# A change to a kernel

A Trainium2 kernel in raw Bass. Each change is traced through the code before it is run; then its result is given, and at the end why.

## The inputs

From the reference program:

~~~python
kernel_name = 'mk_decoder_preln_d2_seqx_r4_7f8960'
~~~

The reference program's inputs, by name, type and shape:

~~~text
x: float32 [16, 512, 256]
ctx_1024: float32 [16, 64, 256]
fside_BxSxS2_0: float32 [16, 512, 64]
mask_BxSxS2_bf1: bool [16, 512, 64]
mask_BxSxS2_ik1: int32 [16, 512, 64]
L0_attn_norm_w: float32 [256]
L0_attn_A_w: float32 [256, 256]
L0_attn_A_b: float32 [256]
L0_attn_B_w: float32 [256, 256]
L0_attn_C_w: float32 [256, 256]
L0_attn_D_w: float32 [256, 256]
L0_attn_out_w: float32 [256, 256]
L0_attn_out_b: float32 [256]
L0_xattn_Wq: float32 [256, 256]
L0_xattn_bq: float32 [256]
L0_xattn_Wk: float32 [256, 256]
L0_xattn_bk: float32 [256]
L0_xattn_Wv: float32 [256, 256]
L0_xattn_bv: float32 [256]
L0_xattn_Wo: float32 [256, 256]
L0_xattn_bo: float32 [256]
L0_ffn_W: float32 [256, 256]
L0_ffn_b: float32 [256]
L0_ffn_V_r: float32 [256, 32]
L0_ffn_C: float32 [256, 32]
L1_attn_W_ih: float32 [80, 256]
L1_attn_W_hh: float32 [80, 20]
L1_attn_b_ih: float32 [80]
L1_attn_b_hh: float32 [80]
L1_attn_W_mu: float32 [3, 20]
L1_attn_b_mu: float32 [3]
L1_attn_W_sig: float32 [1, 20]
L1_attn_b_sig: float32 [1]
L1_xattn_wq_k: float32 [256, 256]
L1_xattn_wq_b: float32 [256]
L1_xattn_wk_k: float32 [256, 256]
L1_xattn_wk_b: float32 [256]
L1_xattn_wv_k: float32 [256, 256]
L1_xattn_wv_b: float32 [256]
L1_xattn_wo_k: float32 [256, 256]
L1_xattn_wo_b: float32 [256]
L1_ffn_w_router: float32 [8, 256]
L1_ffn_w_fc: float32 [8, 128, 256]
L1_ffn_w_proj: float32 [8, 256, 128]
~~~

## The kernel

This version passes the check below. Parts that the changes do not touch are left out, as marked.

~~~python
from contextlib import ExitStack
import concourse.bass as bass
from concourse import mybir
ALU = mybir.AluOpType
ACT = mybir.ActivationFunctionType
F32 = mybir.dt.float32
BF16 = mybir.dt.bfloat16
AX_X = mybir.AxisListType.X
P = 128
B, S, D = 16, 512, 256
SK, H = 64, 16
GB = 4
NC_, NG = S // P, B // GB
NT = GB * P
NH = D // P
NP = H // 2
HD = D // H
PE_ = 20
NE = 8
STEPS = P // NG
EPS = 1e-5
FMAX = 3.4028234663852886e38
VW = 2 * HD + 2
LAYER0_UNITS = (12, 4)
def bodies(stage):
    return NG // 2 if stage < 2 else NG
def lane_unit(lane, stage, r):
    if stage < 2:
        return 0, stage, 2 * r + lane, 2 * stage + r, 2 * stage + r
    if lane == 0:
        return 0, stage, r, NG * (stage - 1) + r, NG * (stage - 1) + r
    return 1, stage - 2, r, NG * (stage - 2) + r, NG * (stage - 2) + LAYER0_UNITS[1] + r
def chunks_done(lane, c):
    return 2 * min(c + 1, 2) + (NG * max(c - 1, 0) if lane == 0 else 0)
LANES = [[lane_unit(lane, stage, r) for stage in range(NC_ + 2) if lane or stage < NC_ for r in range(bodies(stage))]
         for lane in range(2)]
class LayerNorm:
    def __init__(self, lane, sb, sem):
        name, self.first = f"ln{lane}", LAYER0_UNITS[lane]
        self.stats, self.mv = sb(f"{name}_stats", [P, GB, 6]), sb(f"{name}_mv", [P, GB, 2])
        self.ve, self.rstd = sb(f"{name}_ve", [P, 2, GB]), sb(f"{name}_rstd", [P, 2, GB])
        self.tmp = sb(f"{name}_tmp", [P, 4, GB])
        self.small, self.inv, self.normed = sem(f"{name}_small"), sem(f"{name}_inv"), sem(f"{name}_normed")
        self.turned, self.landed = sem(f"{name}_turned"), sem(f"{name}_landed")
    def before(self, layer, n, k):
        return 4 * n + k if layer == 0 else 4 * self.first + 2 * n + k - 4
    def before_small(self, layer, n, k):
        return 26 * n + (0, 11, 16, 21)[k] if layer == 0 else 26 * self.first + 10 * n + 5 * (k - 4)
    def before_roots(self, layer, n, k):
        return 5 * n + (0, 2, 3, 4)[k] if layer == 0 else 5 * self.first + 2 * n + k - 4
class Scan:
    def __init__(self, lane, sem):
        self.x_load, self.base_ready, self.p_ready = sem(f"x_load{lane}"), sem(f"base_ready{lane}"), sem(f"p_ready{lane}")
        self.t_act, self.u_ready, self.a_ready = sem(f"t_act{lane}"), sem(f"u_ready{lane}"), sem(f"a_ready{lane}")
        self.s_carry, self.c_ready, self.s_scan = sem(f"s_carry{lane}"), sem(f"c_ready{lane}"), sem(f"s_scan{lane}")
        self.g_ready, self.y_ready, self.x1_ready = sem(f"g_ready{lane}"), sem(f"y_ready{lane}"), sem(f"x1_ready{lane}")
        self.f_proj, self.f_base, self.x3_ready = sem(f"f_proj{lane}"), sem(f"f_base{lane}"), sem(f"x3_ready{lane}")
        self.xg_pe, self.xg_ready = sem(f"xg_pe{lane}"), sem(f"xg_ready{lane}")
        self.x3_store, self.xln_store = sem(f"x3_store{lane}"), sem(f"xln_store{lane}")
class Attention:
    def __init__(self, name, sem):
        self.q, self.q_ready, self.kbd = sem(f"{name}_q"), sem(f"{name}_q_ready"), sem(f"{name}_kbd")
        self.scores, self.masked, self.top = sem(f"{name}_scores"), sem(f"{name}_masked"), sem(f"{name}_top")
        self.shifted, self.exped, self.summed = sem(f"{name}_shifted"), sem(f"{name}_exped"), sem(f"{name}_summed")
        self.gated, self.turned, self.exT = sem(f"{name}_gated"), sem(f"{name}_turned"), sem(f"{name}_exT")
        self.pv, self.inv, self.o = sem(f"{name}_pv"), sem(f"{name}_inv"), sem(f"{name}_o")
        self.o_turned, self.oT, self.proj = sem(f"{name}_o_turned"), sem(f"{name}_oT"), sem(f"{name}_proj")
        self.base, self.done, self.v_load = sem(f"{name}_base"), sem(f"{name}_done"), sem(f"{name}_v_load")
        self.m_load, self.neg = sem(f"{name}_m_load"), sem(f"{name}_neg")
class Tiles:
    def __init__(self, name, sb):
        self.xres, self.xnat = sb(f"{name}_xres", [P, GB, D]), sb(f"{name}_xnat", [P, GB, D])
        self.xT, self.qT = sb(f"{name}_xT", [P, NH, NT]), sb(f"{name}_qT", [P, NH, NT])
        self.kg = sb(f"{name}_kg", [P, NH, GB, SK])
        self.kbd = [sb(f"{name}_kbd{i}", [P, NH, NE, SK]) for i in range(2)]
        self.vg = sb(f"{name}_vg", [P, GB, NP * VW])
        self.scratch = sb(f"{name}_scratch", [P, 3 * NH * GB * (P + 1)])
        self.ex = [self.scratch[:, i * H * SK:(i + 1) * H * SK].rearrange("p (a k) -> p a k", a=H) for i in range(2)]
        self.exT = self.scratch[:, 2 * H * SK:3 * H * SK].rearrange("p (j a t) -> p j a t", j=2, a=4)
        self.mx, self.sums, self.rs = sb(f"{name}_mx", [P, 4, NE]), sb(f"{name}_sums", [P, 4, NE]), sb(f"{name}_rs", [P, 4, NE])
        self.neg = sb(f"{name}_neg", [P, GB, SK])
def positive(value):
    return not (isinstance(value, int) and value <= 0)
def norm_steps(k, after, rms=False):
    steps = [("dve", "stat", 2 * k + h, 0.9, after[h:h + 1]) for h in range(2)]
    steps += [("pool", "root", k, 1.0, [("stat", 2 * k + 1)])]
    if rms:
        steps += [("dve", "rms", 0, 0.6, [("root", k)]), ("pool", "root", 9, 1.0, [("rms", 0)])]
    steps += [("dve", "norm", 2 * k + h, 0.65, [("root", 9 if rms else k)]) for h in range(2)]
    steps += [("pe", "turn", 2 * k + h, 0.45, [("norm", 2 * k + h)]) for h in range(2)]
    steps += [("act", "land", 2 * k + h, 0.5, [("turn", 2 * k + 1)]) for h in range(2)]
    return steps
def attention_steps(l, k):
    steps = [("pe", "query", h, 1.7, [("land", 2 * k + 1)]) for h in range(2)]
    steps += [("act", "qland", h, 0.6, [("query", h)]) for h in range(2)]
    steps += [("dve", "neg", 0, 0.2, [])]
    for u in range(2 * GB):
        steps += [
            ("pool", "keys", u, 1.0, [("score", u - 4)]),
            ("pe", "score", u, 0.85, [("qland", u % 2), ("keys", u), ("mask", u - 2)]),
            ("dve", "mask", u, 0.6, [("score", u), ("neg", 0), ("pturn", u - 4)]),
            ("dve", "max", u, 0.6, [("mask", u)]),
            ("pool", "shift", u, 1.0, [("max", u)]),
            ("act", "exp", u, 0.5, [("shift", u)])]
        if l == 1:
            steps += [("dve", "sums", u, 0.85, [("exp", u), ("o", u - 4)]), ("pool", "gate", u, 1.22, [("sums", u)])]
        steps += [
            ("pe", "pturn", u, 0.45, [("gate" if l else "exp", u), ("pland" if l else "o", u - 1)]),
            ("act", "pland", u, 0.5, [("pturn", u), ("pv", u - 2)]),
            ("pe", "pv", u, 0.8, [("pland", u), ("o", u - 1)]),
            ("dve", "o", u, 0.2 if l else 0.45, [("pv", u)] + ([("sums", u)] if l else []))]
    steps += [("pool", "orow", 0, 2.3, [("shift", 7)])]
    steps += [("pe", "oturn", h, 0.45, [("o", 4 * h + 3), ("mask", 7)]) for h in range(2)]
    steps += [("act", "oland", h, 0.5, [("oturn", 1)]) for h in range(2)]
    steps += [("pe", "proj", h, 1.75, [("oland", 1)]) for h in range(2)]
    steps += [("dve", "add", h, 0.65, [("proj", h), ("orow", 0)]) for h in range(2)]
    return steps
def layer0_steps():
    steps = norm_steps(0, [], rms=True)
    steps += [("dve", "base", 0, 1.4, [("rms", 0)]), ("pool", "brow", 0, 2.3, [("base", 0)]),
              ("sp", "loadx", 0, 0.1, [("base", 0), ("norm", 1)]), ("dve", "carryin", 0, 0.3, [])]
    before = [[], [], [], [("tanh", 0)], [("u", 0)], [("tanh", 1)], [("tanh", 2)], [("tanh", 3)]]
    for m in range(NH):
        for j in range(4):
            steps += [("pe", "product", 4 * m + j, 1.7, [("land", 1)] + before[4 * m + j])]
            if j != 1:
                steps += [("act", "tanh", 3 * m + max(j - 1, 0), 0.5, [("product", 4 * m + j)])]
        steps += [("dve", "u", m, 0.65, [("tanh", 3 * m), ("product", 4 * m + 1)]), ("dve", "a", m, 0.4, [("tanh", 3 * m + 1)])]
    steps += [("dve", "scan", 0, 1.15, [("a", 1), ("u", 1), ("carryin", 0)]), ("dve", "gated", 0, 1.3, [("scan", 0), ("tanh", 5)])]
    steps += [("pe", "out", h, 1.75, [("gated", 0)]) for h in range(2)]
    steps += [("dve", "x1", h, 0.65, [("out", h), ("brow", 0)]) for h in range(2)]
    steps += norm_steps(1, [("x1", 0), ("x1", 1)]) + attention_steps(0, 1)
    steps += [("sp", "loadc", 0, 0.1, [("pv", 7)])]
    steps += norm_steps(2, [("add", 0), ("add", 1)])
    steps += [("pool", "frow", 0, 2.3, [("norm", 5)])]
    steps += [("pe", "ffn", h, 1.75, [("land", 5)]) for h in range(2)]
    steps += [("dve", "x3", h, 0.65, [("ffn", h), ("frow", 0)]) for h in range(2)]
    steps += norm_steps(3, [("x3", 0), ("x3", 1)])
    steps += [("sp", "store", 0, 0.1, [("norm", 7)]),
              ("pe", "gatein", 0, 1.7, [("land", 7)]), ("act", "gatein", 1, 0.6, [("gatein", 0)])]
    return steps
def layer1_steps(c):
    steps = [("sp", "loadx3", 0, 0.1, []), ("pe", "rows", 0, 0.85, []), ("act", "rows", 1, 0.5, [("rows", 0)]),
             ("dve", "rows", 2, 3.3, [("rows", 0)]), ("dve", "rows", 3, 2.3, [("rows", 2), ("rows", 1)])]
    for i in range(c + 1):
        steps += [
            ("pe", "pos", i, 0.85, [("rows", 3), ("square", i - 1)]),
            ("act", "square", i, 0.5, [("pos", i), ("ctx", i - 2)]),
            ("act", "weight", i, 0.55, [("square", i)]),
            ("pool", "weight2", i, 1.25 if i < c else 2.6, [("weight", i)]),
            ("pe", "ctx", i, 2.6, [("weight2", i)])]
        if i >= 2:
            steps += [("sp", "history", i, 0.1, [("ctx", i - 2)])]
    steps += [("dve", "size", 0, 0.1, [("ctx", c)]), ("pool", "root", 8, 1.0, [("size", 0)])]
    steps += [("dve", "x4", h, 0.85, [("root", 8)]) for h in range(2)]
    steps += [("sp", "history", 9, 0.1, [("ctx", c)])]
    steps += norm_steps(4, [("x4", 0), ("x4", 1)]) + attention_steps(1, 4)
    steps += [("sp", "loadc", 0, 0.1, [("gate", 7), ("pv", 7)])]
    steps += norm_steps(5, [("add", 0), ("add", 1)])
    steps += [("pe", "router", 0, 2.4, [("land", 11)]), ("dve", "router", 1, 0.4, [("router", 0)]),
              ("act", "router", 2, 0.15, [("router", 1)]), ("dve", "router", 3, 0.5, [("router", 2)]),
              ("pe", "router", 4, 0.5, [("router", 3)]), ("act", "router", 5, 0.5, [("router", 4)])]
    for e in range(NE):
        steps += [
            ("pe", "hidden", e, 1.7, [("router", 5), ("kept", e - 2)]),
            ("act", "relu", e, 0.5, [("hidden", e), ("squared", e - 2)]),
            ("dve", "leaky", e, 0.65, [("relu", e)]),
            ("pe", "select", e, 0.25, [("leaky", e)]),
            ("dve", "kept", e, 0.65, [("select", e)]),
            ("act", "squared", e, 0.55, [("kept", e), ("expert", e - 2)]),
            ("pe", "expert", e, 1.75, [("squared", e)])]
    steps += [("dve", "x6", h, 0.65, [("expert", NE - 1)]) for h in range(2)]
    steps += [("sp", "store", 0, 0.1, [("x6", 1)])]
    return steps
def lstm_steps(count):
    steps = [("pool", "slots", k, 0.55, [("gates", 8 * k - 13)]) for k in range(count // 8)]
    for s in range(count):
        steps += [("pe", "gates", s, 0.15, [("state", s - 1), ("slots", s // 8)]), ("act", "tanh", s, 0.15, [("gates", s)]),
                  ("dve", "cell", s, 0.35, [("tanh", s)]), ("act", "tcell", s, 0.15, [("cell", s)]),
                  ("dve", "state", s, 0.35 if s % 8 < 7 else 0.75, [("tcell", s)])]
    return steps
HOPS = {"pe": 0.22, "act": 0.2, "dve": 0.18, "pool": 0.1, "sp": 0.2}
PACE = {0: (0.0, 4.0, 0.4), 1: (96.0, 16.0, 0.6), 2: (120.0, 0.0, 0.3), 3: (136.0, 0.0, 0.25), 4: (124.0, -22.0, 0.15),
        5: (0.0, 0.0, 0.15)}
HALVED = ("product", "query", "out", "proj", "ffn", "hidden", "expert", "gated", "base")
IDLE, FILL, WARM = 0.3, 0.9, (0, 4, 5)
def planned(stage):
    recurrence, (spread, lead, window) = P // bodies(stage), PACE[stage]
    streams = {0: layer0_steps() if stage < NC_ else [], 1: layer1_steps(stage - 2) if stage >= 2 else layer0_steps(),
               2: lstm_steps(recurrence) if 1 <= stage <= NC_ else []}
    steps, after, last = {}, {}, {}
    for stream, found in streams.items():
        for engine, family, index, takes, needs in found:
            needs = [(stream, x[0], 2 * x[1] + 1 if x[0] in HALVED else x[1]) for x in needs if x[1] >= 0]
            halves = 2 if family in HALVED else 1
            for index in range(halves * index, halves * index + halves):
                key = (stream, family, index)
                if (stream, engine, family) in last:
                    needs = needs + [last[stream, engine, family]]
                last[stream, engine, family] = key
                steps[key] = (engine, takes / halves, needs)
    for key, (_, _, needs) in steps.items():
        for x in needs:
            after.setdefault(x, []).append(key)
    rest = {}
    def remaining(key):
        if key not in rest:
            rest[key] = steps[key][1] + HOPS[steps[key][0]] + max([remaining(x) for x in after.get(key, [])], default=0.0)
        return rest[key]
    start, end, free, order = {}, {}, {}, []
    waiting = set(steps)
    while waiting:
        best = None
        for key in waiting:
            engine, takes, needs = steps[key]
            if any(x in waiting for x in needs):
                continue
            ready = max([end[x] + (HOPS[steps[x][0]] if steps[x][0] != engine else 0.1) for x in needs], default=0.0)
            rank = remaining(key) + lead * key[0]
            if key[0] == 2:
                ready = max(ready, spread * key[2] / recurrence) if key[1] == "gates" else ready
                rank += 1000.0
            begin = max(ready, free.get(engine, 0.0))
            offer = (round(begin / window), -rank, begin, key)
            if best is None or offer < best:
                best = offer
        key = best[3]
        engine, takes, _ = steps[key]
        start[key], end[key] = best[2], best[2] + takes
        free[engine] = end[key]
        waiting.remove(key)
        order.append((engine, *key))
    kept, last = [], 0.0
    for who, *key in order:
        key = tuple(key)
        if who == "pe":
            gap = start[key] - last
            if gap > IDLE and stage in WARM:
                kept += [("pe", 3, "warm", i) for i in range(int(gap * FILL / 0.22))]
            last = end[key]
        kept.append((who, *key))
    return kept
PLANS = {stage: planned(stage) for stage in range(6)}
def positions(c, g):
    return sum(range(1, c + 1)) * NG + (c + 1) * g
def run_stages(engine, name, step, lstm_step):
    def body(stage, r):
        for who, stream, family, index in PLANS[stage]:
            if who == name and stream == 2:
                c, per_body = stage - 1, P // bodies(stage)
                lstm_step(family, index, c, per_body * r, P * c + per_body * r, P * c // 8 + per_body // 8 * r)
            elif who == name and family == "warm":
                step(0, stage, family, index, 0, 0, 0, 0)
            elif who == name:
                layer, c, g, n, m = lane_unit(stream, stage, r)
                step(stream, layer, family, index, c, g, n, m)
    for stage in range(NC_ + 2):
        first = 1 if stage <= 2 else 0
        if first:
            body(stage, 0)
        with engine.Fori(first, bodies(stage)) as r:
            body(stage, r)
def decoder_program(nc, a, out):
    ctx = ExitStack()
    with ctx:
        def sb(name, shape, dt=F32):
            return ctx.enter_context(nc.sbuf_tensor(name, shape, dt))
        def ps(name, shape, dt=F32):
            return ctx.enter_context(nc.psum_tensor(name, shape, dt))
        def sem(name):
            return ctx.enter_context(nc.semaphore(name))
        x3_dram = nc.dram_tensor("x3_dram", [B, S, D], F32, kind="Internal").ap()
        xln_dram = nc.dram_tensor("xln_dram", [B, S, D], F32, kind="Internal").ap()
        k_dram = nc.dram_tensor("k_dram", [2, P, NH, B, SK], F32, kind="Internal").ap()
        v_dram = nc.dram_tensor("v_dram", [2, B, P, NP * VW], F32, kind="Internal").ap()
        ident = sb("ident", [P, P])
        tri = sb("tri", [P, P])
        headmask = sb("headmask", [P, NE])
        rank = sb("rank", [P, NE])
        neghalf = sb("neghalf", [P, GB])
        sel = sb("sel", [NE, NE, P], BF16)
        posl = sb("posl", [64, NC_, P])
        jrow = sb("jrow", [1, 2, S])
        wA = sb("wA", [P, NH, D])
# ... lines 285 to 307 left out
        R = sb("R", [P, B, 3 * P])
# ... lines 309 to 339 left out
        KT = [tiles[l].scratch[:, 0:NH * B * SK].rearrange("p (h b k) -> p h b k", h=NH, b=B) for l in range(2)]
        p0 = ps("p0", [P, 3 * NT])
        p1 = ps("p1", [P, 4 * NT])
# ... lines 343 to 357 left out
        l_in, l_pe, l_tanh, l_u, l_c, l_tc, l_h, l_t, l_out = (
            sem(n) for n in ("l_in", "l_pe", "l_tanh", "l_u", "l_c", "l_tc", "l_h", "l_t", "l_out"))
        x3_load, z_pe, z_small, z_exp, u_rows, pos_pe, pos_sq, pos_w, pos_m, pos_w2, ctx_pe, n_a, n_b, x4_ready = (
            sem(n) for n in ("x3_load", "z_pe", "z_small", "z_exp", "u_rows",
                             "pos_pe", "pos_sq", "pos_w", "pos_m", "pos_w2", "ctx_pe", "n_a", "n_b", "x4_ready"))
        r_pe, r_small, r_exp, r_oh, oh_pe, oh_ev, fc_pe, sel_pe, fc_relu, fc_sum, fc_mask, fc_sq, moe_pe, x6_ready, o_store = (
            sem(n) for n in ("r_pe", "r_small", "r_exp", "r_oh", "oh_pe", "oh_ev", "fc_pe", "sel_pe",
                             "fc_relu", "fc_sum", "fc_mask", "fc_sq", "moe_pe", "x6_ready", "o_store"))
        halves = lambda w: w.rearrange("(h p) n -> p h n", p=P)
        unit = lambda t, c, g: t[bass.ds(GB * g, GB), c * P:(c + 1) * P, :].rearrange("b t d -> t b d")
        NLOAD = 0
# ... lines 369 to 399 left out
        NLOAD = 16 * (len(loads) + len(late_loads))
        block = ctx.enter_context(nc.Block())
        @block.sync
        def _(sp):
# ... lines 404 to 420 left out
            def load_x(lane, c, g, n):
                l0 = scans[lane]
                if n:
                    sp.wait_ge(l0.base_ready, n)
                    sp.wait_ge(ln[lane].normed, 2 * ln[lane].before(0, n, 0) - 6)
                sp.dma_start(xin[lane], unit(a["x"], c, g)).then_inc(l0.x_load, 16)
            def load_context(lane, layer, c, g, m):
                t, w = at[lane], tiles[lane]
                if m:
                    sp.wait_ge(t.kbd, 2 * GB * m)
                    sp.wait_ge(t.pv, 2 * GB * m)
                    sp.wait_ge(t.neg, m)
                    if layer == 1 and m > LAYER0_UNITS[lane]:
                        sp.wait_ge(t.gated, 2 * GB * (m - LAYER0_UNITS[lane]))
                sp.dma_start(w.vg[:, :, :], v_dram[layer, bass.ds(GB * g, GB), :, :].rearrange("b p n -> p b n")
                             ).then_inc(t.v_load, 16)
                sp.dma_start(w.kg[:, :, :, :], k_dram[layer, :, :, bass.ds(GB * g, GB), :]).then_inc(t.m_load, 16)
                if layer == 0:
                    sp.dma_start(mask8[lane][:, :, :], unit(a["mask0"], c, g)).then_inc(t.m_load, 16)
                else:
                    sp.dma_start(mask32[:, :, :], unit(a["mask1"], c, g)).then_inc(t.m_load, 16)
                    sp.dma_start(gp[:, :, :], unit(a["fside"], c, g)).then_inc(t.m_load, 16)
            def load_history(i, c, g, n):
                used = positions(c, g) + (i - 1 if i >= 2 else 0)
                for lane in range(2):
                    sp.wait_ge(scans[lane].xln_store, 16 * chunks_done(lane, c))
                if n == 0:
                    sp.wait_ge(scans[1].base_ready, LAYER0_UNITS[1])
                    sp.wait_ge(ln[1].normed, 2 * ln[1].before(1, 0, 4))
                if positive(used):
                    sp.wait_ge(ctx_pe, used)
                sp.dma_start(xln[:, i % 2, :, :], unit(xln_dram, i, g)).then_inc(xln_load[i % 2], 16)
            def sp_step(lane, layer, family, index, c, g, n, m):
                l0 = scans[lane]
                later = LANES[lane][m + 1] if m + 1 < len(LANES[lane]) else None
                if family == "store" and layer == 0:
                    sp.wait_ge(ln[lane].normed, 2 * ln[lane].before(0, n, 4))
                    sp.dma_start(unit(xln_dram, c, g), tiles[lane].xnat[:, :, :]).then_inc(l0.xln_store, 16)
                    sp.dma_start(unit(x3_dram, c, g), tiles[lane].xres[:, :, :]).then_inc(l0.x3_store, 16)
                elif family == "store":
                    sp.wait_ge(x6_ready, 2 * n + 2)
                    sp.dma_start(unit(out, c, g), tiles[1].xres[:, :, :]).then_inc(o_store, 16)
                elif family == "loadx3":
                    if positive(n):
                        sp.wait_ge(o_store, 16 * n)
                    for k in range(2):
                        sp.wait_ge(scans[k].x3_store, 16 * (LAYER0_UNITS[k] if k else chunks_done(k, c)))
                    sp.dma_start(tiles[1].xres[:, :, :], unit(x3_dram, c, g)).then_inc(x3_load, 16)
                elif family == "history" and index < NC_:
                    load_history(index, c, g, n)
                elif later is None:
                    return
                elif family == "loadx" and later[0] == 0:
                    load_x(lane, *later[1:4])
                elif family == "loadc":
                    load_context(lane, later[0], later[1], later[2], m + 1)
                else:
                    for i in range(min(2, later[1] + 1)):
                        load_history(i, *later[1:4])
            for lane in range(2):
                load_x(lane, 0, lane, 0)
                load_context(lane, 0, 0, lane, 0)
            for stage in range(NC_ + 2):
                for r in range(bodies(stage)):
                    for who, lane, family, index in PLANS[stage]:
                        if who == "sp":
                            layer, c, g, n, m = lane_unit(lane, stage, r)
                            sp_step(lane, layer, family, index, c, g, n, m)
            sp.wait_ge(o_store, 16 * NC_ * NG)
        @block.tensor
        def _(pe):
            pe.wait_ge(w_load, NLOAD)
            for h in range(NH):
                i = pe.matmul(banks[0][0][:, h * D:(h + 1) * D], once[0:32, 3, h * P:(h + 1) * P], once[0:32, 2, :],
                              start=True, stop=True)
            i.then_inc(wf_pe, 1)
            n = 0
            for l in range(2):
                for m in range(NH):
                    for j in range(2):
# ... lines 501 to 520 left out
            def turn(l, h, src, done):
                for m in range(NH):
                    for b in (2 * h, 2 * h + 1):
                        i = pe.transpose(banks[l][m][:, b * P:(b + 1) * P], src[:, b, m * P:(m + 1) * P], ident[:, :])
                i.then_inc(done, 1)
            def project(l, b, x, w, done):
                for k in range(NH):
                    i = pe.matmul(pairs[l][:, b * D:(b + 1) * D], x[:, k, b * P:(b + 1) * P], w[:, k, :],
                                  start=(k == 0), stop=(k == NH - 1))
                if b % 2:
                    i.then_inc(done, 1)
            def attention_step(l, layer, family, i_, n, m):
# ... lines 533 to 552 left out
                u, (b, j), N = i_, divmod(i_, 2), 2 * GB * m + i_
                if family == "score":
                    if u < 2:
                        pe.wait_ge(t.q_ready, 2 * m + u + 1)
# ... lines 557 to 559 left out
                    pe.matmul(banks[l][j], w.qT[:, j, b * P:(b + 1) * P],
                              w.kbd[b % 2][:, j, :, :].rearrange("p a k -> p (a k)"), start=True, stop=True
                              ).then_inc(t.scores, 1)
                elif family == "pturn":
                    if layer == 0:
                        pe.wait_ge(t.exped, N + 1)
                    else:
                        pe.wait_ge(t.gated, 2 * GB * n + i_ + 1)
                    if u and l == 0:
                        pe.wait_ge(t.o, N)
                    elif u:
# ... lines 571 to 575 left out
                elif family == "pv":
# ... lines 577 to 581 left out
                    for p in range(4):
                        q = 4 * j + p
                        i = pe.matmul(o_bank[l][:, q * VW:(q + 1) * VW], w.exT[:, j, p, :], w.vg[:, b, q * VW:(q + 1) * VW],
                                      start=True, stop=True)
                    i.then_inc(t.pv, 1)
            def pe_lstm(family, s, c, time, k, pieces):
                if s % 8 == 0:
                    pe.wait_ge(l_in, pieces + s // 8 + 1)
                pe.wait_ge(l_t, k + s + 1)
                pe.matmul(pg[0:B, 0:80], slots[:, s % STEPS, :], wcat[:, :], start=True, stop=True).then_inc(l_pe, 1)
            def pe_step(lane, layer, family, i_, c, g, n, m):
                l0 = scans[lane]
                if family in ("query", "score", "pturn", "pv", "oturn", "proj"):
                    attention_step(lane, layer, family, i_, n, m)
                elif family == "warm":
                    pe.matmul(pg[:, :] if layer == 0 else banks[0][0], warm[:, 0:P], warm[:, :], start=True, stop=True)
                elif family == "turn":
                    k, h = divmod(i_, 2)
                    pe.wait_ge(ln[lane].normed, 2 * ln[lane].before(layer, n, k) + h + 1)
                    turn(lane, h, tiles[lane].xnat, ln[lane].turned)
                elif family == "product":
# ... lines 603 to 606 left out
                    elif i_ == 0:
                        pe.wait_ge(ln[lane].landed, 2 * ln[lane].before(0, n, 0) + 2)
                        if positive(n):
                            pe.wait_ge(l0.xg_ready, n)
                    elif i_ == 4:
# ... lines 612 to 618 left out
                    if k:
                        i.then_inc(l0.p_ready, 1)
                elif family == "out":
                    pe.wait_ge(l0.g_ready, n + 1)
                    project(lane, i_, tiles[lane].qT, wOut, l0.y_ready)
                elif family == "ffn":
                    pe.wait_ge(ln[lane].landed, 2 * ln[lane].before(0, n, 2) + 2)
                    project(lane, i_, tiles[lane].xT, wF, l0.f_proj)
                elif family == "gatein":
                    pe.wait_ge(ln[lane].landed, 2 * ln[lane].before(0, n, 3) + 2)
                    for k in range(NH):
                        i = pe.matmul(banks[lane][2][0:96, :], wih[:, k, :], tiles[lane].xT[:, k, :], start=(k == 0), stop=(k == NH - 1))
                    i.then_inc(l0.xg_pe, 1)
                elif family == "rows":
                    pe.wait_ge(l_out, 4 * NG * (c + 1))
                    pe.matmul(qc, wms[:, :], R[:, bass.ds(GB * g, GB), (c % 3) * P:(c % 3 + 1) * P],
                              start=True, stop=True).then_inc(z_pe, 1)
                elif family == "pos":
                    if i_ == 0:
                        pe.wait_ge(u_rows, 2 * n + 2)
                    else:
                        pe.wait_ge(pos_sq, positions(c, g) + i_)
                    pe.matmul(qb, posl[:, i_, :], urow[:, :], start=True, stop=True).then_inc(pos_pe, 1)
                elif family == "ctx":
                    pe.wait_ge(pos_w2, positions(c, g) + i_ + 1)
                    even, odd = c // 2 + 1, (c + 1) // 2
                    loaded = [sum(k // 2 + 1 for k in range(c)) * NG + even * g,
                              sum((k + 1) // 2 for k in range(c)) * NG + odd * g][i_ % 2] + i_ // 2 + 1
                    pe.wait_ge(xln_load[i_ % 2], 16 * loaded)
                    for b in range(GB):
                        pe.matmul(pairs[1][:, b * D:(b + 1) * D], wT[i_ % 2][:, b * P:(b + 1) * P], xln[:, i_ % 2, b, :],
                                  start=(i_ == 0 and b % 2 == 0), stop=(i_ == c), skip_group_check=True)
                    for b in range(GB):
                        i = pe.matmul(qc[:, b:b + 1], wsq[i_ % 2][:, b * P:(b + 1) * P], ones[:, :],
                                      start=(i_ == 0 and b == 0), stop=(i_ == c), skip_group_check=True)
                    i.then_inc(ctx_pe, 1)
                elif family == "router" and i_ == 0:
                    pe.wait_ge(ln[lane].landed, 2 * ln[lane].before(1, n, 5) + 2)
                    for b in range(GB):
                        for k in range(NH):
# ... lines 659 to 666 left out
                elif family == "hidden":
                    i_, k = divmod(i_, 2)
                    if k == 0 and i_ == 0:
                        pe.wait_ge(oh_ev, n + 1)
                    elif k == 0 and i_ >= 2:
                        pe.wait_ge(fc_mask, NE * n + i_ - 1)
                    i = pe.matmul(banks[1][2 + i_ % 2], wfc[:, k, i_ * P:(i_ + 1) * P], tiles[1].xT[:, k, :],
# ... lines 674 to 676 left out
                elif family == "select":
                    pe.wait_ge(fc_sum, NE * n + i_ + 1)
                    pe.matmul(banks[1][2 + i_ % 2], sel[:, i_, :], ohT[:, :], start=True, stop=True).then_inc(sel_pe, 1)
                elif family == "expert":
                    i_, half = divmod(i_, 2)
                    if half == 0:
                        pe.wait_ge(fc_sq, NE * n + i_ + 1)
                    for b in (2 * half, 2 * half + 1):
                        i = pe.matmul(pairs[1][:, b * D:(b + 1) * D], hq[i_ % 2][:, b * P:(b + 1) * P], wpj[:, i_, :],
                                      start=(i_ == 0 and b % 2 == 0), stop=(i_ == NE - 1), skip_group_check=True)
                    if half:
                        i.then_inc(moe_pe, 1)
            run_stages(pe, "pe", pe_step, pe_lstm)
        @block.scalar
        def _(act):
# ... lines 692 to 702 left out
            def act_lstm(family, s, c, time, k, pieces):
                if family == "tanh":
                    act.wait_ge(l_pe, k + s + 1)
                    act.activation(gates[:, 0:80], pg[0:B, 0:80], ACT.Tanh).then_inc(l_tanh, 1)
                else:
                    act.wait_ge(l_c, k + s + 1)
                    act.activation(tcell[:, :], gates[:, 80:100], ACT.Tanh, scale=0.5).then_inc(l_tc, 1)
            def act_step(lane, layer, family, i_, c, g, n, m):
# ... lines 711 to 746 left out
                elif family == "gatein":
                    act.wait_ge(l0.xg_pe, n + 1)
                    if c == 3:
                        act.wait_ge(z_pe, NG)
                    act.activation(R[0:96, bass.ds(GB * g, GB), (c % 3) * P:(c % 3 + 1) * P],
                                   banks[lane][2][0:96, :].rearrange("p (b t) -> p b t", b=GB), ACT.Identity,
                                   bias=biasG[:, 0:1]).then_inc(l0.xg_ready, 1)
                elif family == "rows":
                    act.wait_ge(z_pe, n + 1)
                    act.activation(zrow[:, 0, :], qc[96:97, :], ACT.Exp, scale=-1.0).then_inc(z_exp, 1)
                elif family == "square":
                    act.wait_ge(pos_pe, positions(c, g) + i_ + 1)
                    if i_ >= 2:
                        act.wait_ge(ctx_pe, positions(c, g) + i_ - 1)
                    act.activation(wT[i_ % 2][:, :], qb, ACT.Square).then_inc(pos_sq, 1)
                elif family == "weight":
                    act.wait_ge(pos_sq, positions(c, g) + i_ + 1)
                    act.activation(wT[i_ % 2][:, :], wT[i_ % 2][:, :], ACT.Exp, scale=-1.0).then_inc(pos_w, 1)
                elif family == "router" and i_ == 2:
                    act.wait_ge(r_small, 4 * n + 2)
                    act.activation(lg[:, 1, :, :], lg[:, 0, :, :], ACT.Exp).then_inc(r_exp, 1)
# ... lines 768 to 782 left out
        def _(dve):
# ... lines 784 to 841 left out
            def statistics(s, h, small, src):
                for b in (2 * h, 2 * h + 1):
                    i = dve.bn_stats(s.stats[:, b, :], src[:, b, :])
                i.then_inc(s.small, 1)
                dve.wait_ge(s.small, small + 2 * h + 1)
                dve.memset(s.tmp[:, 0, h:h + 1], 0.0)
                for b in (2 * h, 2 * h + 1):
                    i = dve.bn_aggr(s.mv[:, b, :], s.stats[:, b, :])
                i.then_inc(s.small, 1)
                if h:
                    dve.wait_ge(s.small, small + 4)
                    dve.tensor_scalar(s.ve[:, 0, :], s.mv[:, :, 1], EPS, None, ALU.add).then_inc(s.small, 1)
            def rms(s, small, roots):
                dve.wait_ge(s.inv, roots + 1)
                dve.tensor_tensor(s.tmp[:, 0, :], s.rstd[:, 0, :], s.rstd[:, 0, :], ALU.mult).then_inc(s.small, 1)
                dve.wait_ge(s.small, small + 6)
                dve.tensor_tensor(s.tmp[:, 1, :], s.tmp[:, 0, :], s.mv[:, :, 1], ALU.mult).then_inc(s.small, 1)
                dve.wait_ge(s.small, small + 7)
                dve.tensor_scalar(s.ve[:, 1, :], s.tmp[:, 1, :], EPS, None, ALU.add).then_inc(s.small, 1)
                dve.tensor_tensor(s.tmp[:, 2, :], s.mv[:, :, 0], s.rstd[:, 0, :], ALU.mult).then_inc(s.small, 1)
                dve.tensor_scalar(s.tmp[:, 0, :], s.rstd[:, 0, :], 1.0, None, ALU.add).then_inc(s.small, 1)
            def normalise(s, h, scale, src, dst):
                for b in (2 * h, 2 * h + 1):
                    i = dve.tensor_scalar(dst[:, b, :], src[:, b, :], s.mv[:, b, 0:1], scale[:, b:b + 1],
                                          ALU.subtract, ALU.mult)
                i.then_inc(s.normed, 1)
            def add_product(l, h, done):
                x = tiles[l].xres[:, 2 * h:2 * h + 2, :]
                dve.tensor_tensor(x, banks[l][h].rearrange("p (b d) -> p b d", b=2), x, ALU.add).then_inc(done, 1)
            def attention_step(l, layer, family, i_, n, m):
# ... lines 872 to 874 left out
                if family == "neg":
                    if layer == 0:
                        dve.wait_ge(t.m_load, 32 * n + 32)
                        dve.tensor_scalar(w.neg[:, :, :], mask8[l][:, :, :], 1.0, FMAX, ALU.subtract, ALU.mult).then_inc(t.neg, 1)
                    else:
                        dve.wait_ge(t.m_load, 32 * LAYER0_UNITS[l] + 48 * n + 48)
                        dve.tensor_scalar(w.neg[:, :, :], mask32[:, :, :], 1.0, 1e9, ALU.subtract, ALU.mult).then_inc(t.neg, 1)
                elif family == "mask":
                    if u == 0:
                        dve.wait_ge(t.neg, m + 1)
                    if u >= 4:
                        dve.wait_ge(t.turned, N - 3)
                    dve.wait_ge(t.scores, N + 1)
                    dve.tensor_tensor(w.ex[b % 2][:, heads, :], banks[l][j].rearrange("p (a k) -> p a k", a=NE),
                                      w.neg[:, b:b + 1, :].broadcast_to([P, NE, SK]), ALU.add).then_inc(t.masked, 1)
                elif family == "max":
                    dve.wait_ge(t.masked, N + 1)
# ... lines 892 to 914 left out
            def dve_step(lane, layer, family, i_, c, g, n, m):
                s, l0, w = ln[lane], scans[lane], tiles[lane]
                if family in ("neg", "mask", "max", "sums", "o", "add"):
                    attention_step(lane, layer, family, i_, n, m)
                elif family == "stat":
# ... lines 920 to 931 left out
                elif family == "norm":
# ... lines 933 to 938 left out
                    if h == 0:
                        dve.wait_ge(s.inv, s.before_roots(0, n, 0) + 2)
                        dve.tensor_tensor(s.tmp[:, 1, :], s.rstd[:, 0, :], s.rstd[:, 1, :], ALU.mult).then_inc(s.small, 1)
                        if positive(n):
                            dve.wait_ge(l0.xln_store, 16 * n)
                            dve.wait_ge(s.turned, 2 * s.before(0, n, 0))
                        dve.wait_ge(s.small, s.before_small(0, n, 0) + 11)
                    normalise(s, h, s.tmp[:, 1, :], xin[lane], w.xnat)
                elif family == "base":
                    if i_ == 0:
                        if positive(n):
                            dve.wait_ge(l0.x3_store, 16 * n)
                        dve.wait_ge(s.small, s.before_small(0, n, 0) + 10)
# ... lines 952 to 996 left out
                elif family == "x3":
# ... lines 998 to 1000 left out
                    add_product(lane, i_, l0.x3_ready)
                elif family == "rows":
                    position_rows(i_, c, g, n)
                elif family == "size":
                    dve.wait_ge(ctx_pe, positions(c, g) + c + 1)
                    dve.tensor_scalar(nrm[:, 0, :], qc[:, 0:GB], 1e-24, None, ALU.max).then_inc(n_a, 1)
                elif family == "x4":
                    if i_ == 0:
                        dve.wait_ge(n_b, n + 1)
# ... lines 1010 to 1041 left out
                elif family == "x6":
                    if i_ == 0:
                        dve.wait_ge(moe_pe, NE * n + NE)
                    add_product(1, i_, x6_ready)
            def position_rows(part, c, g, n):
                m3 = lambda j: mrow[:, j, :].rearrange("p (b t) -> p b t", b=GB)
                z3 = lambda j: zrow[:, j, :].rearrange("p (b t) -> p b t", b=GB)
                J = jrow[:, 0:1, c * P:(c + 1) * P].broadcast_to([1, GB, P])
                RJ = jrow[:, 1:2, c * P:(c + 1) * P].broadcast_to([1, GB, P])
# ... lines 1051 to 1058 left out
                    dve.tensor_tensor(z3(2), z3(2), J, ALU.mult).then_inc(z_small, 1)
                    dve.wait_ge(z_small, 5 * n + 2)
                    dve.tensor_tensor(m3(1)[:, :, 1:P + 1], z3(1), z3(2), ALU.add).then_inc(z_small, 1)
                    return
                dve.wait_ge(z_small, 5 * n + 3)
                dve.tensor_tensor_scan(mrow[:, 2, :], mrow[:, 0, :], mrow[:, 1, :], 0.0, ALU.mult, ALU.add).then_inc(z_small, 1)
                dve.wait_ge(z_exp, n + 1)
                dve.tensor_scalar(zrow[:, 0, :], zrow[:, 0, :], 1.0, 0.5 ** 0.5, ALU.add, ALU.mult).then_inc(z_small, 1)
                dve.wait_ge(z_small, 5 * n + 4)
                dve.tensor_scalar(mcarry[:, bass.ds(GB * g, GB)].rearrange("p (b o) -> p b o", o=1), m3(2)[:, :, P:P + 1],
                                  1.0, None, ALU.mult)
                dve.wait_ge(z_small, 5 * n + 5)
                dve.tensor_tensor(urow[0:1, :].rearrange("p (b t) -> p b t", b=GB), z3(0), RJ, ALU.mult).then_inc(u_rows, 1)
                dve.scalar_tensor_tensor(urow[32:33, :].rearrange("p (b t) -> p b t", b=GB), m3(2)[:, :, 1:P + 1], -1.0,
                                         z3(0), ALU.mult, ALU.mult).then_inc(u_rows, 1)
            def dve_lstm(family, s, c, time, k, pieces):
                k = k + s
                if family == "cell":
                    dve.wait_ge(l_tanh, k + 1)
                    dve.scalar_tensor_tensor(uprod[:, :], gates[:, 0:40], 1.0, gates[:, 60:100], ALU.add, ALU.mult).then_inc(l_u, 1)
                    dve.wait_ge(l_u, k + 1)
                    dve.scalar_tensor_tensor(gates[:, 80:100], uprod[:, 20:40], 0.5, uprod[:, 0:20], ALU.mult,
                                             ALU.add).then_inc(l_c, 1)
                    return
                dve.wait_ge(l_tc, k + 1)
                dve.scalar_tensor_tensor(hnew[0:B, 0:PE_], gates[:, 40:60], 1.0, tcell[:, :], ALU.add,
                                         ALU.mult).then_inc(l_h, 1)
                dve.wait_ge(l_h, k + 1)
                if s % STEPS == STEPS - 1:
                    dve.transpose(slots[96:128, 0:2, :].rearrange("p s b -> p (s b)"), hnew[:, :])
                dve.transpose(slots[96:128, s % STEPS + 1:s % STEPS + 3, :].rearrange("p s b -> p (s b)"), hnew[:, :]).then_inc(l_t, 1)
                if s % 8 == 7:
                    dve.wait_ge(l_t, k + 2)
                    dve.tensor_scalar(R[96:128, :, bass.ds((c % 3) * P + time + s - 7, 8)].rearrange("p b t -> p t b"),
                                      slots[96:128, s % STEPS - 6:s % STEPS + 2, :], 1.0, None, ALU.mult).then_inc(l_out, 1)
            run_stages(dve, "dve", dve_step, dve_lstm)
        @block.gpsimd
        def _(pool):
            pool.wait_ge(prep_done, 1)
            def add_row(l, row, done):
                w = tiles[l]
                pool.tensor_tensor(w.xres[:, :, :], w.xres[:, :, :],
                                   row[:, :].rearrange("p (o d) -> p o d", o=1).broadcast_to([P, GB, D]),
                                   ALU.add).then_inc(done, 1)
            def pool_lstm(family, i_, c, time, k, pieces):
                if i_ == 0:
                    for lane in range(2):
                        pool.wait_ge(scans[lane].xg_ready, chunks_done(lane, c))
                if positive(k - 24 + 8 * i_):
                    pool.wait_ge(l_pe, k - 24 + 8 * i_)
                at_ = 8 * (i_ % (STEPS // 8))
                pool.tensor_copy(slots[0:96, at_:at_ + 8, :],
                                 R[0:96, :, bass.ds((c % 3) * P + time + 8 * i_, 8)].rearrange("p b t -> p t b")
                                 ).then_inc(l_in, 1)
            def pool_step(lane, layer, family, i_, c, g, n, m):
                t, w, l0, s = at[lane], tiles[lane], scans[lane], ln[lane]
                b, j = divmod(i_, 2)
                N = 2 * GB * m + i_
                if family == "root":
                    if i_ == 8:
                        pool.wait_ge(n_a, n + 1)
                        pool.tensor_tensor(nrm[:, 1, :], nrm[:, 0, :], neghalf[:, :], ALU.pow).then_inc(n_b, 1)
                    elif i_ == 9:
# ... lines 1122 to 1134 left out
                elif family == "keys":
                    if i_ == 0:
                        pool.wait_ge(t.m_load, 32 * n + 32 if layer == 0 else 32 * LAYER0_UNITS[lane] + 48 * n + 48)
                    if positive(N - 3):
                        pool.wait_ge(t.scores, N - 3)
                    pool.tensor_tensor(
# ... lines 1141 to 1163 left out
def _constants():
    import numpy as np
    p = np.arange(P)
    gatesel = np.zeros((80, 80), np.float32)
    for j in range(PE_):
        gatesel[j, j] = gatesel[20 + j, 20 + j] = gatesel[60 + j, 40 + j] = 0.5
        gatesel[40 + j, 60 + j] = 1.0
    posl = np.zeros((64, NC_, P), np.float32)
    posl[0] = np.arange(S).reshape(NC_, P)
    posl[32] = 1.0
    j = np.arange(1, S + 1, dtype=np.float32)
    sel = np.repeat(np.eye(NE, dtype=np.float32)[:, :, None], P, axis=2)
    return {
        "c_ident": np.eye(P, dtype=np.float32), "c_tri": (p[:, None] <= p[None, :]).astype(np.float32),
        "c_headmask": (p[:, None] // HD == np.arange(NE)[None, :]).astype(np.float32),
        "c_rank": np.tile(np.arange(NE, 0, -1, dtype=np.float32), (P, 1)),
# ... lines 1180 to 1182 left out
def kernel(**inputs):
    import numpy as _np
    import concourse.bacc as _bacc
    from concourse import mybir as _mybir
    from concourse.bass_utils import run_bass_kernel_spmd as _run
    i = {k: _np.asarray(v) for k, v in inputs.items()}
    columns = lambda v: v.reshape(NH, P).T
# ... lines 1190 to 1212 left out
    data.update(_constants())
    nc = _bacc.Bacc("TRN2", target_bir_lowering=False, num_devices=1)
    arrays, args = {}, {}
    for name, v in data.items():
        v = _np.ascontiguousarray(v)
        arrays[f"in_{name}"] = v
        args[name] = nc.dram_tensor(f"in_{name}", v.shape, _mybir.dt.from_np(v.dtype), kind="ExternalInput").ap()
    out = nc.dram_tensor("out_0", (B, S, D), F32, kind="ExternalOutput").ap()
# ... lines 1221 to 1224 left out
~~~

## The check

Each version is built for the chip and then run in the instruction-level simulator with its race detector on. The run must end, and the outputs must be finite and agree with the reference within bounds. A version can fail by a data race, a semaphore race, a deadlock, NaN or inf, wrong values, a read of memory that it has not written, or a refusal by the build. The simulator fills memory that was never written with NaN and refuses most reads of bytes that still belong to an earlier tile.

## Change 1, to the kernel above

~~~diff
--- before.py
+++ after.py
@@ -90,7 +90,7 @@
     steps += [("pe", "turn", 2 * k + h, 0.45, [("norm", 2 * k + h)]) for h in range(2)]
     steps += [("act", "land", 2 * k + h, 0.5, [("turn", 2 * k + 1)]) for h in range(2)]
     return steps
-def attention_steps(l, k):
+def attention_steps(l, k, ahead=False):
     steps = [("pe", "query", h, 1.7, [("land", 2 * k + 1)]) for h in range(2)]
     steps += [("act", "qland", h, 0.6, [("query", h)]) for h in range(2)]
     steps += [("dve", "neg", 0, 0.2, [])]
@@ -98,7 +98,7 @@
         steps += [
             ("pool", "keys", u, 1.0, [("score", u - 4)]),
             ("pe", "score", u, 0.85, [("qland", u % 2), ("keys", u), ("mask", u - 2)]),
-            ("dve", "mask", u, 0.6, [("score", u), ("neg", 0), ("pturn", u - 4)]),
+            ("dve", "mask", u, 0.6, [("score", u), ("neg", 0), ("pturn", u - 4)] + ([("rows", 3)] if u == 0 and ahead else [])),
             ("dve", "max", u, 0.6, [("mask", u)]),
             ("pool", "shift", u, 1.0, [("max", u)]),
             ("act", "exp", u, 0.5, [("shift", u)])]
@@ -139,12 +139,11 @@
     steps += [("sp", "store", 0, 0.1, [("norm", 7)]),
               ("pe", "gatein", 0, 1.7, [("land", 7)]), ("act", "gatein", 1, 0.6, [("gatein", 0)])]
     return steps
-def layer1_steps(c):
-    steps = [("sp", "loadx3", 0, 0.1, []), ("pe", "rows", 0, 0.85, []), ("act", "rows", 1, 0.5, [("rows", 0)]),
-             ("dve", "rows", 2, 3.3, [("rows", 0)]), ("dve", "rows", 3, 2.3, [("rows", 2), ("rows", 1)])]
+def layer1_steps(c, ahead):
+    steps = [("sp", "loadx3", 0, 0.1, [])]
     for i in range(c + 1):
         steps += [
-            ("pe", "pos", i, 0.85, [("rows", 3), ("square", i - 1)]),
+            ("pe", "pos", i, 0.85, [("square", i - 1)]),
             ("act", "square", i, 0.5, [("pos", i), ("ctx", i - 2)]),
             ("act", "weight", i, 0.55, [("square", i)]),
             ("pool", "weight2", i, 1.25 if i < c else 2.6, [("weight", i)]),
@@ -154,7 +153,10 @@
     steps += [("dve", "size", 0, 0.1, [("ctx", c)]), ("pool", "root", 8, 1.0, [("size", 0)])]
     steps += [("dve", "x4", h, 0.85, [("root", 8)]) for h in range(2)]
     steps += [("sp", "history", 9, 0.1, [("ctx", c)])]
-    steps += norm_steps(4, [("x4", 0), ("x4", 1)]) + attention_steps(1, 4)
+    if ahead:
+        steps += [("pe", "rows", 0, 0.85, [("size", 0)]), ("act", "rows", 1, 0.5, [("rows", 0)]),
+                  ("dve", "rows", 2, 3.3, [("rows", 0)]), ("dve", "rows", 3, 2.3, [("rows", 2), ("rows", 1)])]
+    steps += norm_steps(4, [("x4", 0), ("x4", 1)]) + attention_steps(1, 4, ahead)
     steps += [("sp", "loadc", 0, 0.1, [("gate", 7), ("pv", 7)])]
     steps += norm_steps(5, [("add", 0), ("add", 1)])
     steps += [("pe", "router", 0, 2.4, [("land", 11)]), ("dve", "router", 1, 0.4, [("router", 0)]),
@@ -184,9 +186,9 @@
         5: (0.0, 0.0, 0.15)}
 HALVED = ("product", "query", "out", "proj", "ffn", "hidden", "expert", "gated", "base")
 IDLE, FILL, WARM = 0.3, 0.9, (0, 4, 5)
-def planned(stage):
+def planned(stage, ahead):
     recurrence, (spread, lead, window) = P // bodies(stage), PACE[stage]
-    streams = {0: layer0_steps() if stage < NC_ else [], 1: layer1_steps(stage - 2) if stage >= 2 else layer0_steps(),
+    streams = {0: layer0_steps() if stage < NC_ else [], 1: layer1_steps(stage - 2, ahead) if stage >= 2 else layer0_steps(),
                2: lstm_steps(recurrence) if 1 <= stage <= NC_ else []}
     steps, after, last = {}, {}, {}
     for stream, found in streams.items():
@@ -240,12 +242,13 @@
             last = end[key]
         kept.append((who, *key))
     return kept
-PLANS = {stage: planned(stage) for stage in range(6)}
+PLANS = {(stage, ahead): planned(stage, ahead) for stage in range(NC_ + 2) for ahead in (False, True)
+         if stage >= 2 or not ahead}
 def positions(c, g):
     return sum(range(1, c + 1)) * NG + (c + 1) * g
 def run_stages(engine, name, step, lstm_step):
-    def body(stage, r):
-        for who, stream, family, index in PLANS[stage]:
+    def body(stage, r, ahead=False):
+        for who, stream, family, index in PLANS[stage, ahead]:
             if who == name and stream == 2:
                 c, per_body = stage - 1, P // bodies(stage)
                 lstm_step(family, index, c, per_body * r, P * c + per_body * r, P * c // 8 + per_body // 8 * r)
@@ -253,13 +256,23 @@
                 step(0, stage, family, index, 0, 0, 0, 0)
             elif who == name:
                 layer, c, g, n, m = lane_unit(stream, stage, r)
+                if family == "rows":
+                    g, n, m = g + 1, n + 1, m + 1
                 step(stream, layer, family, index, c, g, n, m)
-    for stage in range(NC_ + 2):
-        first = 1 if stage <= 2 else 0
-        if first:
-            body(stage, 0)
-        with engine.Fori(first, bodies(stage)) as r:
+    for stage in range(2):
+        body(stage, 0)
+        with engine.Fori(1, bodies(stage)) as r:
             body(stage, r)
+    for stage in range(2, NC_ + 2):
+        for who, index in (("pe", 0), ("act", 1), ("dve", 2), ("dve", 3)):
+            if who == name:
+                layer, c, g, n, m = lane_unit(1, stage, 0)
+                step(1, layer, "rows", index, c, g, n, m)
+        if stage == 2:
+            body(stage, 0, ahead=True)
+        with engine.Fori(1 if stage == 2 else 0, NG - 1) as r:
+            body(stage, r, ahead=True)
+        body(stage, NG - 1)
 def decoder_program(nc, a, out):
     ctx = ExitStack()
     with ctx:
@@ -482,7 +495,7 @@
                 load_context(lane, 0, 0, lane, 0)
             for stage in range(NC_ + 2):
                 for r in range(bodies(stage)):
-                    for who, lane, family, index in PLANS[stage]:
+                    for who, lane, family, index in PLANS[stage, stage >= 2 and r < NG - 1]:
                         if who == "sp":
                             layer, c, g, n, m = lane_unit(lane, stage, r)
                             sp_step(lane, layer, family, index, c, g, n, m)
@@ -631,6 +644,8 @@
                     i.then_inc(l0.xg_pe, 1)
                 elif family == "rows":
                     pe.wait_ge(l_out, 4 * NG * (c + 1))
+                    if positive(n):
+                        pe.wait_ge(n_a, n)
                     pe.matmul(qc, wms[:, :], R[:, bass.ds(GB * g, GB), (c % 3) * P:(c % 3 + 1) * P],
                               start=True, stop=True).then_inc(z_pe, 1)
                 elif family == "pos":
@@ -640,6 +655,8 @@
                         pe.wait_ge(pos_sq, positions(c, g) + i_)
                     pe.matmul(qb, posl[:, i_, :], urow[:, :], start=True, stop=True).then_inc(pos_pe, 1)
                 elif family == "ctx":
+                    if i_ == 0 and positive(n):
+                        pe.wait_ge(x6_ready, 2 * n)
                     pe.wait_ge(pos_w2, positions(c, g) + i_ + 1)
                     even, odd = c // 2 + 1, (c + 1) // 2
                     loaded = [sum(k // 2 + 1 for k in range(c)) * NG + even * g,
@@ -1071,6 +1088,7 @@
                 dve.tensor_tensor(urow[0:1, :].rearrange("p (b t) -> p b t", b=GB), z3(0), RJ, ALU.mult).then_inc(u_rows, 1)
                 dve.scalar_tensor_tensor(urow[32:33, :].rearrange("p (b t) -> p b t", b=GB), m3(2)[:, :, 1:P + 1], -1.0,
                                          z3(0), ALU.mult, ALU.mult).then_inc(u_rows, 1)
+                dve.wait_ge(u_rows, 2 * n + 2)
             def dve_lstm(family, s, c, time, k, pieces):
                 k = k + s
                 if family == "cell":
~~~

### Trace

**Step 1. Hunks in order.**
- `attention_steps`: `mask` 0 gains the plan need `("rows", 3)` when ahead.
- `layer1_steps`: `rows` leaves the head of the unit, and `pos` loses its `rows` need. When ahead, `rows` 0 to 3 follow `size` and `x4`.
- `planned`, `PLANS`: keyed by (stage, ahead).
- `run_stages`: `rows` in a body gets g+1, n+1, m+1. Each stage ≥ 2 gets a prologue for g=0, ahead bodies for r=0..2 and a plain body for r=3.
- sync: picks `PLANS[stage, stage >= 2 and r < NG - 1]`.
- PE `rows`: new wait `n_a >= n`. PE `ctx` 0: new wait `x6_ready >= 2n`.
- DVE `position_rows`: trailing wait `u_rows >= 2n+2`.
- Memory concerned: `qc`, `qb`, `pairs[1]`, `urow`, `zrow`, `mrow`, `mcarry`, `R`.

**Step 2. Trip counts.** Stage 2: the prologue issues rows n=0, body 0 issues n=1, `Fori(1, 3)` issues 2 and 3, and the plain body 3 issues none. Stage 3: the prologue has n=4, `Fori(0, 3)` gives 5, 6, 7, then the plain body. Stage 5 starts at 12 and ends at 15. Each n occurs once and in order, so `z_pe` n+1, `z_exp` n+1, `z_small` 5n+k and `u_rows` 2n+2 keep their meaning. All engines use the same body sequence, and sync's condition picks the same plan for r=0..2 and r=3.

**Step 3. Does `l_out` allow the prologue?** The wait is 16(c+1). One chunk has 128 steps and one increment per 8, hence 16. Chunk c runs in stage c+1, and the prologue stands at the head of stage c+2. At stage 2, 16 increments are issued before it. No cycle there.

**Step 4. Can the new PE waits lock?** In body n, `rows` is issued with n+1 and waits for `n_a >= n+1`, which `size` of unit n raises. `size` waits for `ctx_pe` at `positions(c, g) + c + 1`. The plan places `rows` 0 after `size`, and `size` after the last `ctx`, so PE has already issued those ctx products. `ctx` 0 of unit n waits for `x6_ready >= 2n`; n earlier units give two each, and DVE issues them in earlier bodies after `moe_pe`, from PE's earlier bodies. In the stage 3 prologue, `n_a >= 4` is met by units 0 to 3. Every arrow points backwards in the plans.

**Step 5. `qc` being overwritten early.** Unit n's norm sums sit in `qc[:, 0:GB]`, read by `size`, whose completion increments `n_a`. The rows product waits for that. In the other direction, `ctx` 0 of unit n+1 rewrites `qc`. It follows `pos` 0, which waits for `u_rows`. That needs `z_exp` (ACT has read `qc[96:97]`) and the `z_small` chain of DVE's part 2. Some lines of part 2 are left out, but its final increment comes after its reads on the FIFO engine. Closed.

**Step 6. Does attention reuse the `qc` bank while rows reads it?** The allocation lines for `qb` and `qc` are left out. `p0` has 3 banks of 2 KiB and `p1` 4; `pairs[1]` and the scores need the first two of `p1`, and `hidden` uses `banks[1][2 + i_ % 2]`. An alias with bank 2 or 3 is therefore likely. `turn` and `score` write banks 0 and 1. The transposes of probabilities and the `pv` product follow `exped` and `gated`, hence `mask` 0. DVE issues `mask` 0 after `rows` 3, whose last act is now `dve.wait_ge(u_rows, 2 * n + 2)`; it also waited for ACT's `z_exp`. So both readers of `qc` are finished before `mask` 0 starts. The query destination is among omitted lines; its handoff `if u < 2: pe.wait_ge(t.q_ready, 2 * m + u + 1)` before the score to `banks[l][j]` is consistent with banks 0 and 1, though it does not prove it.

**Step 7. Is `urow` overwritten while `pos` still reads it?** Unit n's pos products all precede its last ctx on PE. The Trainium skill's tensor-engine page states that matmuls complete in program order. `size` has seen the last `ctx_pe`, then `n_a`, the rows product and `z_pe` follow before DVE writes `urow` again. `pos` of unit n+1 uses the value prepared in body n. Does `urow` survive attention and the experts? The product contracts 64 rows while the code rewrites only rows 0 and 32, so the other rows must persist across units already. Transient aliasing is thus unlikely, although the allocation is omitted.

**Step 8. `zrow` and `mrow`.** ACT rewrites `zrow[:, 0, :]` after `z_pe` n+1. Unit n's last readers are the two `urow` writes counted in `u_rows`; DVE waited for 2n+2, and the rows product is behind `size` on DVE. Closed. `mcarry` columns for g+1 were written a chunk earlier, before many waited DVE events; the chunk-0 initialisation lies in omitted lines, and its c value is unchanged.

**Step 9. What the old late `rows` used to order.** Previously `u_rows` stood after unit n-1's `x6` on DVE, so it kept ctx off `pairs[1]` until x6 had read it. The replacement is `pe.wait_ge(x6_ready, 2 * n)` before `ctx` 0; both halves are counted. `pos` 0 can now start before x6 finishes, but writes `qb`. Readers of banks 2 and 3 were relu, leaky and kept: the last expert waits for `fc_sq` 8(n-1)+8, which follows kept 7 through `fc_mask`, as its plan need has it. Kept and relu of expert 6 are older on their engines. PE then issues pos, so this closes.

**Step 10. `wT`, `wsq`.** ACT's `square` 0 of the next unit waits for `pos_pe`; PE issued that pos after all ctx products of the previous unit, so reads of `wT` are complete. `weight` and pool's `weight2` continue the same chain. With i ≥ 2, the `ctx_pe` wait is unchanged.

**Step 11. `R`.** Rows of chunk c reads slot c%3 in stage c+2, the recurrence works in slot (c+1)%3, and gatein in (c+2)%3. Moving rows one unit earlier within the stage keeps them distinct. The guard `z_pe >= NG` for c=3 sees 4 after stage 2's rows 0 to 3, of which the last is issued in body 2. No cycle.

**Step 12. First stage-2 prologue.** In the old plan `rows` had no needs and could be offered at time 0, so its place relative to lane 1's last gatein is hardly different. If `qc` were bank 2, the ordering against ACT's gatein read would depend on omitted allocation lines. DVE's prologue still stands after all of lane 1's layer-0 work, and `pos` waits for it.

**Step 13. Weighing.** No printed line yields a cycle, a missed count or an unordered access. The riskiest new accesses are the rows product into `qc` in mid-unit, closed by `n_a` and by `mask` 0 behind the `u_rows` wait, and `ctx` 0 on `pairs[1]`, closed by `x6_ready`. The residual risk is a bank or buffer alias in omitted lines, which would show as a data race if its accesses are unordered. The forecast is a pass.

Verdict before the run: it passes the check (chance of passing: 82 in 100).

### Result

The version passed the check.

## Why change 1 passed

A near version failed with a data race:

~~~text
PsumBankConflict: PSUM bank conflict (core 0): PE WRITE(p1) and the earlier DVE READ(p1) both use PSUM bank 3, partitions 0-31, and nothing orders them: the earlier instruction is DVE instruction #5650 and engine PE is only synchronized with DVE instructions through #5649.
Prior Instruction I-21304 : DVE TensorTensor wait:S[moe_pe]>=R[DVE_tmp_21189] out=[dt.float32@l1_xres_set:[[1024, 128], [1, 512]]] in=[dt.float32@p1_set:[[2048, 128], [1, 512]], dt.float32@l1_xres_set:[[1024, 128], [1, 512]]] op=AluOpType.add  update:S[x6_ready]++1
[cut]
~~~

From that version to this one:

~~~diff
--- before.py
+++ after.py
@@ -656,4 +656,6 @@
                     pe.matmul(qb, posl[:, i_, :], urow[:, :], start=True, stop=True).then_inc(pos_pe, 1)
                 elif family == "ctx":
+                    if i_ == 0 and positive(n):
+                        pe.wait_ge(x6_ready, 2 * n)
                     pe.wait_ge(pos_w2, positions(c, g) + i_ + 1)
                     even, odd = c // 2 + 1, (c + 1) // 2
~~~

The sharpest risk is `ctx` 0 of unit n, which starts a new sum in `pairs[1]` while `x6` of unit n-1 still reads the expert sum there through `add_product(1, i_, x6_ready)`.

In the kernel before the change, `rows` of unit n ran on DVE after that `x6`. `pos` 0 waited for `u_rows >= 2 * n + 2`, and `ctx` 0 followed through `pos_w2`. The change issues `rows` one unit early, so that wait is already met and says nothing about `x6`. The line that restores the order is `pe.wait_ge(x6_ready, 2 * n)`: `x6` increments once per half, so 2n covers both halves of every earlier unit.

The near version lacks only this wait. Its message names a PE write to `p1` against the DVE add that reads `p1`, writes `l1_xres_set` and updates `S[x6_ready]`, in PSUM bank 3. That bank fits the first bank of `p1` if `p0`, with 3 * 512 fp32 (three banks), lies before it. The PE instruction is cut from the message; `ctx` 0 follows from the one differing line.

The deciding rule is in the message and the Trainium skill's PSUM page: two engines on one bank and quadrant must be ordered. On a chip the page gives `PSUM_COLLISION` if they overlap; not run.

The early overwrite of `qc` is held by `pe.wait_ge(n_a, n)`.

The trace in hindsight. The forecast was right. Step 9 decided it: it names the lost order between `x6` and `ctx` 0 on `pairs[1]` and the `x6_ready` wait that replaces it, which the near version's failure confirms. Steps 5, 6, 7, 8 and 12 lean partly on left-out lines: part 2 of `position_rows`, the placing of `qb` and `qc`, the query destination, the allocation of `urow`, and the set-up of `mcarry`. The pass settles for the simulator that no bank or buffer alias among these is left unordered, but does not show where they lie.

To carry over. When a producer is moved a unit ahead of its consumer, list what its semaphore ordered by the way, here the last read of a PSUM bank about to be rewritten, and check that a wait on that reader replaces it.
